# A change to a kernel

A Trainium2 kernel in Tile. Each change is traced through the code before it is run; then its result is given, and at the end why.

## The kernel

This version passes the check below.

~~~python
from contextlib import ExitStack
import numpy as np
import concourse.bass as bass
import concourse.tile as tile
from concourse import mybir
from concourse._compat import with_exitstack
F32 = mybir.dt.float32
AF = mybir.ActivationFunctionType
ALU = mybir.AluOpType
PSUM = bass.MemoryType.PSUM
DRAM = bass.MemoryType.DRAM
P = 128
C = 64
W = 128
HH = W // 2
N = 512
SEQ = N // W
NCH = W // SEQ
NS = 16
NQ = 4
NG = 4
NTAP = 4
EPS = 1e-5
LAG = 4
GPS = (2, 5, 9, 12, 15)
@with_exitstack
def tile_mamba2d_then_resblock(ctx: ExitStack, tc: tile.TileContext, x, par, gn, p_w, o_w, new_p, bn, cst, out):
    nc = tc.nc
    B = x.shape[0]
    FREE = HH * W
    NT = FREE // N
    const = ctx.enter_context(tc.tile_pool(name="const", bufs=1))
    dram = ctx.enter_context(tc.tile_pool(name="dram", bufs=1, space=DRAM))
    x1_d = dram.tile([B, P, FREE], F32, name="x1_d")
    c1_d = dram.tile([B, P, FREE], F32, name="c1_d")
    c2_d = dram.tile([B, P, FREE], F32, name="c2_d")
    w2_d = dram.tile([P, 2, 3, P], F32, name="w2_d")
    st1_d = dram.tile([P, B, NT, 6], F32, name="st1_d")
    def load(shape, src, name):
        t = const.tile(shape, F32, name=name)
        nc.sync.dma_start(out=t, in_=src)
        return t
    gmat = load([P, P], cst["gmat"], "gmat")
    gnw = load([P, 1], gn[0], "gnw")
    gnb = load([P, 1], gn[1], "gnb")
    bnp = [load([P, 1], v, f"bn{i}") for i, v in enumerate(bn)]
    w1 = const.tile([P, 2, 3, P], F32, name="w1")
    fold = const.tile([P, 32], F32, name="fold")
    wt = []
    with tc.tile_pool(name="prep", bufs=2) as prep, tc.tile_pool(name="prep_ps", bufs=2, space=PSUM) as prep_ps:
        ident = prep.tile([P, P], F32, name="ident", bufs=1)
        nc.sync.dma_start(out=ident, in_=cst["ident"])
        iv = ident.rearrange("p (c n) -> p n c", n=4)
        nc.vector.tensor_add(fold, iv[:, 0, :], iv[:, 1, :])
        nc.vector.tensor_add(fold, fold, iv[:, 2, :])
        nc.vector.tensor_add(fold, fold, iv[:, 3, :])
        for o, p in enumerate(par):
            inw = prep.tile([P, 2 * P], F32, name="inw")
            for hf in range(2):
                nc.sync.dma_start(out=inw[hf * C : (hf + 1) * C, :], in_=p["in_wT"])
            cw = prep.tile([P, NTAP, P], F32, name="cw")
            nc.scalar.dma_start(out=cw, in_=p["conv_wT"].partition_broadcast(P))
            wc = const.tile([P, 2, NTAP, P], F32, name=f"wc{o}")
            wz = const.tile([P, 2, P], F32, name=f"wz{o}")
            nc.vector.memset(wc, 0.0)
            nc.vector.memset(wz, 0.0)
            for hf in range(2):
                h = slice(hf * C, (hf + 1) * C)
                for j in range(NTAP):
                    nc.vector.tensor_mul(wc[h, hf, j, :], inw[h, 0:P], cw[h, j, :])
                nc.vector.tensor_copy(wz[h, hf, :], inw[h, P : 2 * P])
            xpr = prep.tile([4, P], F32, name="xpr")
            nc.sync.dma_start(out=xpr, in_=p["xp_w"][0:4, :])
            dtw = prep.tile([4, P], F32, name="dtw")
            nc.sync.dma_start(out=dtw, in_=p["dt_wT"])
            wd_ps = prep_ps.tile([P, P], F32, name="wd_ps")
            nc.tensor.matmul(wd_ps, xpr, dtw, start=True, stop=True)
            wd = const.tile([P, P], F32, name=f"wd{o}")
            nc.vector.tensor_copy(wd, wd_ps)
            xpT = const.tile([P, 4 + 2 * NS], F32, name=f"xpT{o}")
            nc.scalar.dma_start(out=xpT, in_=p["xp_wT"])
            wb = const.tile([P, NG, 32, 4], F32, name=f"wb{o}")
            for g in range(NG):
                nc.vector.tensor_copy(
                    wb[:, g], xpT[:, 4 + 4 * g : 8 + 4 * g].unsqueeze(1).to_broadcast([P, 32, 4])
                )
            A = const.tile([P, NQ, NG], F32, name=f"A{o}")
            av = p["A_log"].rearrange("(q c) (g n) -> q g c n", c=32, n=4)
            with nc.allow_non_contiguous_dma(reason="a few hundred elements, once"):
                for q in range(NQ):
                    for g in range(NG):
                        nc.scalar.dma_start(out=A[:, q, g : g + 1], in_=av[q, g].unsqueeze(2))
            nc.scalar.activation(A, A, AF.Exp)
            nc.vector.tensor_scalar(A, A, -1.0, None, ALU.mult)
            owT = prep.tile([P, C], F32, name="owT")
            nc.scalar.dma_start(out=owT, in_=p["out_wT"])
            wo = const.tile([P, 2, C], F32, name=f"wo{o}")
            for hf in range(2):
                nc.vector.tensor_scalar(wo[:, hf, :], owT, 0.25, None, ALU.mult)
            dcol = prep.tile([P, 1], F32, name="dcol")
            nc.sync.dma_start(out=dcol, in_=p["D"])
            dg = const.tile([P, P], F32, name=f"dg{o}")
            nc.vector.tensor_scalar(dg, ident, dcol, None, ALU.mult)
            wt.append(
                dict(
                    wc=wc, wz=wz, wd=wd, wb=wb.rearrange("p g c n -> p (g c n)"), wbc=xpT[:, 4:], A=A, wo=wo,
                    conv_b=load([P, 1], p["conv_b"], f"conv_b{o}"),
                    dt_b=load([P, 1], p["dt_b"], f"dt_b{o}"),
                    dg=dg,
                )
            )
        NPAR = p_w.shape[0]
        npb = prep.tile([P, NPAR], F32, name="npb", bufs=1)
        nc.sync.dma_start(out=npb, in_=new_p.partition_broadcast(P))
        osc = prep.tile([P, 1], F32, name="osc", bufs=1)
        nc.vector.memset(osc, 1.0)
        nc.vector.tensor_copy(osc[C:P, :], npb[C:P, NPAR - 1 : NPAR])
        wacc = prep.tile([P, 9, C], F32, name="wacc", bufs=1)
        wflat = wacc.rearrange("p k c -> p (k c)")
        nc.scalar.dma_start(out=wflat, in_=o_w)
        nc.vector.tensor_scalar(wflat, wflat, osc, None, ALU.mult)
        PB = 8
        for i0 in range(0, NPAR, PB):
            pt = prep.tile([P, PB, 9 * C], F32, name="pt")
            nc.sync.dma_start(out=pt, in_=p_w[i0 : i0 + PB].rearrange("i p f -> p i f"))
            for i in range(PB):
                nc.vector.scalar_tensor_tensor(
                    wflat, pt[:, i, :], npb[:, i0 + i : i0 + i + 1], wflat, ALU.mult, ALU.add
                )
        w2s = prep.tile([P, 2, 3, P], F32, name="w2s", bufs=1)
        for k, w in enumerate((w1, w2s)):
            nc.vector.memset(w, 0.0)
            for blk in range(2):
                for e in range(2):
                    for m in range(2):
                        kh = 2 * blk - e - m + 1
                        if 0 <= kh < 3:
                            nc.sync.dma_start(
                                out=w[e * C : (e + 1) * C, blk, :, m * C : (m + 1) * C],
                                in_=wacc[k * C : (k + 1) * C, 3 * kh : 3 * kh + 3, :],
                            )
        nc.sync.dma_start(out=w2_d, in_=w2s)
    def pooled(small, ps, mv, mat, tag):
        mean_ps, var_ps = ps
        nc.tensor.matmul(mean_ps, mat, mv[:, 0:1], start=True, stop=True)
        mean = small.tile([P, 1], F32, name=f"m_{tag}", tag="mean")
        nc.vector.tensor_copy(mean, mean_ps)
        dev = small.tile([P, 1], F32, name=f"d_{tag}", tag="dev")
        nc.vector.tensor_sub(dev, mv[:, 0:1], mean)
        v = small.tile([P, 1], F32, name=f"v_{tag}", tag="v")
        nc.vector.scalar_tensor_tensor(v, dev, dev, mv[:, 1:2], ALU.mult, ALU.add)
        nc.tensor.matmul(var_ps, mat, v, start=True, stop=True)
        ve = small.tile([P, 1], F32, name=f"ve_{tag}", tag="ve")
        nc.vector.tensor_scalar(ve, var_ps, EPS, None, ALU.add)
        sq = small.tile([P, 1], F32, name=f"sq_{tag}", tag="sq")
        nc.scalar.activation(sq, ve, AF.Sqrt)
        r = small.tile([P, 1], F32, name=f"r_{tag}", tag="r")
        nc.vector.reciprocal(r, sq)
        t = small.tile([P, 1], F32, name=f"t_{tag}", tag="t")
        nc.vector.tensor_mul(t, r, r)
        nc.vector.tensor_mul(t, t, ve)
        nc.vector.tensor_scalar(t, t, -0.5, 1.5, ALU.mult, ALU.add)
        nc.vector.tensor_mul(r, r, t)
        return mean, r
    def affine(small, mean, r, w, b, tag):
        s = small.tile([P, 1], F32, name=f"s_{tag}", tag="s")
        nc.vector.tensor_mul(s, r, w)
        t = small.tile([P, 1], F32, name=f"b_{tag}", tag="b")
        nc.vector.tensor_mul(t, mean, s)
        nc.vector.tensor_sub(t, b, t)
        return s, t
    with ExitStack() as st:
        big = st.enter_context(tc.tile_pool(name="big", bufs=1))
        rep = st.enter_context(tc.tile_pool(name="rep", bufs=2))
        unit = st.enter_context(tc.tile_pool(name="unit", bufs=8))
        work = st.enter_context(tc.tile_pool(name="work", bufs=2))
        small = st.enter_context(tc.tile_pool(name="small", bufs=2))
        scratch = st.enter_context(tc.tile_pool(name="scratch", bufs=2, space=DRAM))
        psa = st.enter_context(tc.tile_pool(name="psa", bufs=1, space=PSUM))
        psm = st.enter_context(tc.tile_pool(name="psm", bufs=1, space=PSUM))
        xt = big.tile([P, HH, W], F32, name="xt")
        xp = big.tile([P, HH, W], F32, name="xp")
        strips = []
        for k in range(2):
            strip = big.tile([P, SEQ + 1, W + 2], F32, name=f"strip{k}")
            nc.vector.memset(strip, 0.0)
            strips.append(strip)
        zeros = big.tile([P, 2, SEQ], F32, name="zeros")
        nc.vector.memset(zeros, 0.0)
        def load_image(b):
            xb = x[b].rearrange("p (h w) -> p h w", w=W)
            RB = HH // 8
            for k in range(8):
                nc.sync.dma_start(out=xt[:, k * RB : (k + 1) * RB, :], in_=xb[:, k * RB : (k + 1) * RB, :])
        def project(ps, lhsT, g, s, start, stop):
            ps = ps.rearrange("p (q t) -> p q t", t=W)
            if g["o"] == 0:
                hf, r = divmod(SEQ * g["i"], HH)
                lo, hi = max(s, 0), W + min(s, 0)
                nc.tensor.matmul(
                    ps[:, :, lo:hi], lhsT[hf], xt[:, r : r + SEQ, lo - s : hi - s], start=start, stop=stop
                )
                return
            for hf in range(2):
                lo, hi = max(hf * HH + s, 0), min((hf + 1) * HH + s, W)
                nc.tensor.matmul(
                    ps[:, :, lo:hi], lhsT[hf], g["xc"][:, :, lo - s - hf * HH : hi - s - hf * HH],
                    start=start and hf == 0, stop=stop and hf == 1, skip_group_check=True,
                )
        def prepare(g, before):
            w = wt[g["o"]]
            if g["o"] == 1:
                g["xc"] = work.tile([P, SEQ, HH], F32, name="xc", bufs=1)
                i = SEQ * g["i"]
                nc.scalar.copy(g["xc"], xt.rearrange("p h w -> p w h")[:, i : i + SEQ, :])
            yield
            cp = psm.tile([P, 2, N], F32, name="cp", tag="pt")
            for d in range(2):
                for s in range(NTAP):
                    j = NTAP - 1 - s
                    project(
                        cp[:, d, :], [w["wc"][:, 0, j, :], w["wc"][:, 1, j, :]], g,
                        s if d == 0 else -s, s == 0, s == NTAP - 1,
                    )
                    if s % 2:
                        yield
            u = work.tile([P, 2, N], F32, name="u")
            nc.scalar.activation(u, cp, AF.Silu, bias=w["conv_b"])
            if before is not None:
                nc.scalar.activation(before["sz"], before["sz"], AF.Silu)
            g["u"] = u
            yield
            dp = psm.tile([P, 2, N], F32, name="dp", tag="pt")
            for d in range(2):
                nc.tensor.matmul(dp[:, d, :], w["wd"], u[:, d, :], start=True, stop=True)
            yield
            nc.scalar.activation(dp, dp, AF.Softplus, bias=w["dt_b"])
            yield
            dd = g["dd"] = scratch.tile([2, 2, 32, NQ, N], F32, name="dd")
            def keep(k, v):
                for q in range(NQ):
                    nc.sync.dma_start(
                        out=dd[k, :, :, q, :].rearrange("d c t -> c d t"), in_=v[32 * q : 32 * (q + 1)]
                    )
            du = work.tile([P, 2, N], F32, name="du", tag="nat")
            nc.vector.tensor_mul(du, dp, u)
            dl = work.tile([P, 2, N], F32, name="dl", tag="nat")
            nc.scalar.copy(dl, dp)
            keep(1, du)
            keep(0, dl)
            yield
            bp = psm.tile([P, 2, N], F32, name="bp", tag="pt")
            for d in range(2):
                nc.tensor.matmul(bp[0 : 2 * NS, d, :], w["wbc"], u[:, d, :], start=True, stop=True)
            replicate(g, 0, 0)
            yield
            bc = work.tile([2 * NS, 2, N], F32, name="bc", tag="nat")
            nc.scalar.copy(bc, bp[0 : 2 * NS])
            bd = scratch.tile([2 * NS, 2, N], F32, name="bd")
            nc.sync.dma_start(out=bd, in_=bc)
            g["bd"] = bd
            replicate(g, 1, 0)
            yield
            replicate(g, 0, 1)
            yield
            zp = psa.tile([P, N], F32, name="zp", tag="b")
            project(zp, [w["wz"][:, 0, :], w["wz"][:, 1, :]], g, 0, True, True)
            g["sz"] = work.tile([P, N], F32, name="sz")
            nc.scalar.copy(g["sz"], zp)
            replicate(g, 1, 1)
            yield
        def replicate(g, half, d):
            for k, what in enumerate(("dl", "du")):
                t = rep.tile([P, 2, N], F32, name=what, bufs=5)
                src = g["dd"][k, d, :, 2 * half : 2 * half + 2, :].rearrange("c q t -> c (q t)")
                nc.sync.dma_start(
                    out=t.rearrange("p q t -> p (q t)"), in_=src.unsqueeze(1).to_broadcast([32, 4, 2 * N])
                )
                g[what, half, d] = t
        def where(r):
            ng, k = divmod(r, 4)
            return k % 2, ng, k // 2
        def c_rows(g, ng):
            t = rep.tile([P, 2, N], F32, name="c", bufs=2)
            src = g["bd"][NS + 4 * ng : NS + 4 * ng + 4].rearrange("n d t -> n (d t)")
            nc.sync.dma_start(out=t.rearrange("p d t -> p (d t)"), in_=src.partition_broadcast(32))
            g["c", ng] = t
        def b_tile(g, r):
            half, ng, d = where(r)
            t = rep.tile([P, N], F32, name="bt", bufs=3)
            nc.sync.dma_start(out=t, in_=g["bd"][4 * ng : 4 * ng + 4, d, :].partition_broadcast(32))
            g["bt", r] = t
        def b_rows(g, r):
            half, ng, d = where(r)
            pb = psa.tile([P, N], F32, name="pb", tag="b")
            nc.tensor.matmul(pb, wt[g["o"]]["wb"][:, P * ng : P * (ng + 1)], g["u"][:, d, :], start=True, stop=True)
            g["pb"] = pb
        def decay(g, r):
            half, ng, d = where(r)
            dA = g["dA", r] = psa.tile([P, 2, SEQ, W], F32, name=f"dA{half}")
            t, edge = (slice(1, W), 0) if d == 0 else (slice(0, W - 1), W - 1)
            nc.scalar.copy(dA[:, :, :, edge], zeros)
            dl = g["dl", half, d].rearrange("p q (s t) -> p q s t", t=W)
            for j in range(2):
                nc.scalar.activation(
                    dA[:, j, :, t], dl[:, j, :, t], AF.Exp, scale=wt[g["o"]]["A"][:, 2 * half + j, ng : ng + 1]
                )
        def drive(g, r):
            half, ng, d = where(r)
            s = unit.tile([P, 2, N], F32, name="s")
            engine, b = (nc.gpsimd, g.pop(("bt", r))) if r in GPS else (nc.vector, g["pb"])
            engine.tensor_mul(s, g["du", half, d], b.unsqueeze(1).to_broadcast([P, 2, N]))
            g["s", r] = s
        def scan(g, r):
            half, ng, d = where(r)
            a = g.pop(("dA", r)).rearrange("p j s t -> p (j s t)")
            s = g["s", r].rearrange("p j t -> p (j t)")
            if d == 0:
                nc.vector.tensor_tensor_scan(s, a, s, 0.0, ALU.mult, ALU.add)
            else:
                nc.vector.tensor_tensor_scan(s[:, ::-1], a[:, ::-1], s[:, ::-1], 0.0, ALU.mult, ALU.add)
        def weigh(g, r):
            half, ng, d = where(r)
            s, c = g["s", r], g["c", ng][:, d, :]
            nc.gpsimd.tensor_mul(s, s, c.unsqueeze(1).to_broadcast([P, 2, N]))
        def skip(g):
            g["yp"] = psa.tile([P, N], F32, name="yp")
            for d in range(2):
                nc.tensor.matmul(
                    g["yp"], wt[g["o"]]["dg"], g["u"][:, d, :], start=d == 0, stop=False, skip_group_check=True
                )
        def add_up(g, r):
            for half in range(2):
                s = g.pop(("s", r + half))
                for j in range(2):
                    q = 2 * half + j
                    nc.tensor.matmul(
                        g["yp"][32 * q : 32 * (q + 1), :], fold, s[:, j, :], start=False, stop=r == UN - 2,
                        skip_group_check=True,
                    )
        def gate(g):
            g["y"] = work.tile([P, N], F32, name="y", tag="tok", bufs=3)
            nc.vector.tensor_mul(g["y"], g["yp"], g["sz"])
        def emit(g):
            o, i, w = g["o"], g["i"], wt[g["o"]]
            op = psm.tile([P, 2, N], F32, name="op", tag="pt")[:, 0, :]
            nc.tensor.matmul(op, w["wo"].rearrange("p h c -> p (h c)"), g["y"], start=True, stop=True)
            yield
            o3 = op.rearrange("p (q t) -> p q t", t=W)
            if o == 0:
                hf, r = divmod(SEQ * i, HH)
                hs = slice(hf * C, (hf + 1) * C)
                nc.scalar.copy(xp[hs, r : r + SEQ, :], o3[hs])
            else:
                for hf in range(2):
                    hs = slice(hf * C, (hf + 1) * C)
                    v = xp[hs, :, SEQ * i : SEQ * (i + 1)].rearrange("p h w -> p w h")
                    nc.vector.tensor_add(v, o3[hs, :, hf * HH : (hf + 1) * HH], v)
                if i == 0:
                    stats[g["b"]] = small.tile([P, NCH, 6], F32, name="gst", bufs=1)
                nc.vector.bn_stats(stats[g["b"]][:, i, :], xp[:, :, SEQ * i : SEQ * (i + 1)])
            yield
        def normalize(b, stt):
            xf = xp.rearrange("p h w -> p (h w)")
            mv = small.tile([P, 2], F32, name="gmv")
            nc.vector.bn_aggr(mv, stt)
            ps = psm.tile([P, 2, N], F32, name="gps", tag="pt")
            mean, r = pooled(small, [ps[:, j, 0:1] for j in range(2)], mv, gmat, "gn")
            s, t = affine(small, mean, r, gnw, gnb, "gn")
            yield
            for k in range(NT):
                c = slice(N * k, N * (k + 1))
                nc.scalar.activation(xf[:, c], xf[:, c], AF.Silu, bias=t, scale=s)
                xr = work.tile([P, N], F32, name="xr", tag="tok", bufs=3)
                nc.sync.dma_start(out=xr, in_=x[b][:, c])
                yield
                nc.gpsimd.tensor_add(xr, xr, xf[:, c])
                nc.sync.dma_start(out=x1_d[b][:, c], in_=xr)
                yield
        def strip_of(b, t, k):
            x1 = x1_d[b].rearrange("p (h w) -> p h w", w=W)
            strip = strips[k % 2]
            for e in range(2):
                es = slice(e * C, (e + 1) * C)
                rows = [2 * SEQ * t + 2 * j - e for j in range(SEQ + 1)]
                for hf in range(2):
                    js = [j for j, r in enumerate(rows) if hf * HH <= r < (hf + 1) * HH]
                    if js:
                        r = rows[js[0]] - hf * HH
                        nc.sync.dma_start(
                            out=strip[es, js[0] : js[-1] + 1, 1 : W + 1],
                            in_=x1[hf * C : (hf + 1) * C, r : r + 2 * len(js) - 1 : 2, :],
                        )
                if rows[0] < 0:
                    nc.vector.memset(strip[es, 0, :], 0.0)
                if rows[-1] >= W:
                    nc.vector.memset(strip[es, SEQ, :], 0.0)
        def conv1(b):
            order = [0, 1, 9, 2, 10, 3, 11, 4, 12, 5, 13, 6, 14, 7, 15, 8]
            strip_of(b, order[0], 0)
            st1 = small.tile([P, NT, 6], F32, name="st1", bufs=1)
            yield
            for k, t in enumerate(order):
                if k + 1 < NT:
                    strip_of(b, order[k + 1], k + 1)
                ps = psm.tile([P, 2, N], F32, name="cps", tag="pt")[:, 0, :]
                for kw in range(3):
                    for blk in range(2):
                        nc.tensor.matmul(
                            ps.rearrange("p (r w) -> p r w", w=W), w1[:, blk, kw, :],
                            strips[k % 2][:, blk : blk + SEQ, kw : kw + W],
                            start=(kw == 0 and blk == 0), stop=(kw == 2 and blk == 1),
                        )
                    yield
                cs = work.tile([P, N], F32, name="cs", tag="tok", bufs=3)
                nc.scalar.copy(cs, ps)
                nc.sync.dma_start(out=c1_d[b][:, t * N : (t + 1) * N], in_=cs)
                yield
                nc.vector.bn_stats(st1[:, t, :], cs)
                if k == NT - 1:
                    nc.sync.dma_start(out=st1_d[:, b], in_=st1)
                yield
        UN = 4 * NG
        PER = 2 * NCH
        PREP = (0, 1, 2, 3, 4, 5, 6, 8, 9, 10, 11, 12, 13)
        OUT = 12
        NORM = (5, 7)
        CONV = (14, 15, 0, 1, 2)
        gs = [dict(b=b, o=o, i=i) for b in range(B) for o in range(2) for i in range(NCH)]
        total = UN * len(gs)
        stats = {}
        pieces, norm, conv3, output = (iter(()) for _ in range(4))
        def at(s):
            return gs[s // UN], s % UN
        def fetch(s):
            if s < total and s % UN in GPS:
                b_tile(*at(s))
        def fetch_c(s):
            if s < total and s % 4 == 0:
                g, r = at(s)
                c_rows(g, where(r)[1])
        def ahead(r):
            return 2 if r == GPS[0] else 3
        with tc.manual_schedule():
            load_image(0)
            for _ in prepare(gs[0], None):
                pass
            fetch_c(0)
            fetch_c(4)
            for s in range(7):
                fetch(s)
            decay(*at(0))
            b_rows(*at(0))
            drive(*at(0))
            for s in range(total + UN):
                n, r = divmod(s, UN)
                live = n < len(gs)
                prev = gs[n - 1] if n else None
                if r == 0:
                    for _ in pieces:
                        pass
                    pieces = prepare(gs[n + 1], gs[n]) if n + 1 < len(gs) else iter(())
                if s + 1 < total:
                    decay(*at(s + 1))
                    if (s + 1) % UN not in GPS:
                        drive(*at(s + 1))
                for k in (2, 3):
                    if s + k < total and (s + k) % UN in GPS and ahead((s + k) % UN) == k:
                        drive(*at(s + k))
                if live:
                    scan(*at(s))
                    weigh(*at(s))
                if r == LAG - 1 and prev:
                    gate(prev)
                if s == total - 1:
                    nc.scalar.activation(gs[n]["sz"], gs[n]["sz"], AF.Silu)
                if s % 2 == 0 and s + 2 < total:
                    b_rows(*at(s + 2))
                if r in CONV and n % PER > 5 or r >= CONV[0] and n % PER == 5:
                    next(conv3, None)
                if r in PREP:
                    next(pieces, None)
                if r == LAG and live:
                    skip(gs[n])
                if s % 2 == 0 and LAG <= s < total + LAG:
                    add_up(*at(s - LAG))
                if r in NORM and n % PER:
                    next(norm, None)
                fetch(s + 7)
                fetch_c(s + 3)
                if r == OUT and prev:
                    if n % PER == 5:
                        next(conv3, None)
                    output = emit(prev)
                    next(output)
                elif r == OUT + 1:
                    next(output, None)
                    if n % PER == 0 and prev:
                        for _ in conv3:
                            pass
                        norm = normalize(prev["b"], stats.pop(prev["b"]))
                        next(norm)
                        conv3 = conv1(prev["b"])
                elif r == 8 and live and n % PER == PER - 2 and gs[n]["b"] + 1 < B:
                    load_image(gs[n]["b"] + 1)
            for _ in range(2 * 5):
                next(norm)
            next(conv3)
            for _ in range(NT):
                for _ in range(2):
                    next(norm, None)
                for _ in range(5):
                    next(conv3)
    with ExitStack() as st:
        big = st.enter_context(tc.tile_pool(name="big2", bufs=1))
        stage = st.enter_context(tc.tile_pool(name="stage", bufs=3))
        small = st.enter_context(tc.tile_pool(name="small2", bufs=1))
        psm = st.enter_context(tc.tile_pool(name="psm2", bufs=1, space=PSUM))
        psw = st.enter_context(tc.tile_pool(name="psw2", bufs=3, space=PSUM))
        w2 = big.tile([P, 2, 3, P], F32, name="w2")
        nc.sync.dma_start(out=w2, in_=w2_d)
        bmat = small.tile([P, P], F32, name="bmat")
        nc.sync.dma_start(out=bmat, in_=cst["bmat"])
        st1 = small.tile([P, B, NT, 6], F32, name="st1")
        nc.sync.dma_start(out=st1, in_=st1_d)
        mv = small.tile([P, 2], F32, name="mv1")
        nc.vector.bn_aggr(mv, st1.rearrange("p b t s -> p (b t s)"))
        pps = psm.tile([P, 4], F32, name="pps")
        mean, r = pooled(small, [pps[:, 0:1], pps[:, 1:2]], mv, bmat, "bn1")
        s, t = affine(small, mean, r, bnp[0], bnp[1], "bn1")
        xps = []
        for k in range(2):
            xp = big.tile([P, HH + 1, W + 2], F32, name=f"xp{k}")
            nc.vector.memset(xp, 0.0)
            xps.append(xp)
        st2 = small.tile([P, B, NT, 6], F32, name="st2")
        RB = HH // 4
        for b in range(B):
            xp = xps[b % 2]
            cb = c1_d[b].rearrange("p (h w) -> p h w", w=W)
            for k in range(0, HH + 1, RB):
                ct = stage.tile([P, RB, W], F32, name="ct")
                for e in range(2):
                    es = slice(e * C, (e + 1) * C)
                    lo, hi = max(k, e), min(k + RB, HH + e)
                    if lo < hi:
                        nc.scalar.dma_start(out=ct[es, lo - k : hi - k, :], in_=cb[es, lo - e : hi - e, :])
                        if k == 0 or k == HH:
                            nc.scalar.activation(
                                xp[es, lo:hi, 1 : W + 1], ct[es, lo - k : hi - k, :], AF.Relu, bias=t[es], scale=s[es]
                            )
                if 0 < k < HH:
                    nc.scalar.activation(xp[:, k : k + RB, 1 : W + 1], ct, AF.Relu, bias=t, scale=s)
            c2v = c2_d[b].rearrange("(v c) (j e w) -> v c j e w", c=C, e=2, w=W)
            for k in range(0, NT, 2):
                ps = psw.tile([P, 2, N], F32, name="cps")
                for j in range(2):
                    for kw in range(3):
                        for blk in range(2):
                            r = SEQ * (k + j) + blk
                            nc.tensor.matmul(
                                ps[:, j, :].rearrange("p (r w) -> p r w", w=W), w2[:, blk, kw, :],
                                xp[:, r : r + SEQ, kw : kw + W],
                                start=(kw == 0 and blk == 0), stop=(kw == 2 and blk == 1),
                            )
                    nc.vector.bn_stats(st2[:, b, k + j, :], ps[:, j, :])
                cs = stage.tile([P, 2 * N], F32, name="cs")
                nc.scalar.copy(cs, ps.rearrange("p j n -> p (j n)"))
                hf, j0 = divmod(SEQ * k, HH // 2)
                for e in range(2):
                    nc.sync.dma_start(
                        out=c2v[hf, :, j0 : j0 + 2 * SEQ, e, :],
                        in_=cs[e * C : (e + 1) * C].rearrange("p (j w) -> p j w", w=W),
                    )
        mv2 = small.tile([P, 2], F32, name="mv2")
        nc.vector.bn_aggr(mv2, st2.rearrange("p b t s -> p (b t s)"))
        mean, r = pooled(small, [pps[:, 2:3], pps[:, 3:4]], mv2, bmat, "bn2")
        s, t = affine(small, mean, r, bnp[2], bnp[3], "bn2")
        CH = 2048
        for b in range(B):
            for k in range(0, FREE, CH):
                cc = stage.tile([P, CH], F32, name="cc")
                nc.sync.dma_start(out=cc, in_=c2_d[b, :, k : k + CH])
                xx = stage.tile([P, CH], F32, name="xx")
                nc.scalar.dma_start(out=xx, in_=x1_d[b, :, k : k + CH])
                nc.vector.scalar_tensor_tensor(cc, cc, s, xx, ALU.mult, ALU.add)
                nc.scalar.activation(cc, cc, AF.Relu, bias=t)
                nc.gpsimd.dma_start(out=out[b, :, k : k + CH], in_=cc)
def _constants():
    p = np.arange(P)
    sel = np.zeros((4, 2 * NS, 2 * NS), np.float32)
    sel[[0, 2, 3]] = np.eye(2 * NS)
    c = p % C
    gmat = np.where(c[:, None] // 16 == c[None, :] // 16, 1.0 / 32, 0.0).astype(np.float32)
    bmat = np.where(c[:, None] == c[None, :], 0.5, 0.0).astype(np.float32)
    return {"sel": sel.reshape(P, 2 * NS), "ident": np.eye(P, dtype=np.float32), "gmat": gmat, "bmat": bmat}
def kernel(**inputs):
    import concourse.bacc as bacc
    from concourse.bass_utils import run_bass_kernel_spmd as run
    inputs = {k: np.asarray(v) for k, v in inputs.items()}
    nc = bacc.Bacc("TRN2", target_bir_lowering=False, num_devices=1)
    arrays = {}
    def give(name, a):
        a = np.ascontiguousarray(a)
        arrays[name] = a
        return nc.dram_tensor(name, a.shape, mybir.dt.from_np(a.dtype), kind="ExternalInput").ap()
    def twice(v):
        return np.concatenate([v, v]).reshape(P, 1)
    x = inputs["x"]
    B = x.shape[0]
    xh = give("x_h", x.reshape(B, C, 2, HH, W).transpose(0, 2, 1, 3, 4).reshape(B, P, HH * W))
    par = []
    for o in ("row", "col"):
        g = {k: inputs[f"L0_conv_{o}_{k}"] for k in ("in_w", "conv_w", "conv_b", "xp_w", "dt_w", "dt_b", "A_log", "D", "out_w")}
        laid = {
            "in_wT": g["in_w"].T,
            "conv_wT": g["conv_w"][:, 0, :].T,
            "conv_b": g["conv_b"].reshape(P, 1),
            "xp_w": g["xp_w"],
            "xp_wT": g["xp_w"].T,
            "dt_wT": g["dt_w"].T,
            "dt_b": g["dt_b"].reshape(P, 1),
            "A_log": g["A_log"],
            "D": g["D"].reshape(P, 1),
            "out_wT": g["out_w"].T,
        }
        par.append({k: give(f"{o}_{k}", v) for k, v in laid.items()})
    gn = [give(f"gn_{k}", twice(inputs[f"L0_conv_gn_{k}"])) for k in ("w", "b")]
    pw = inputs["L1_conv_P_weight"]
    p_w = give("p_w", pw.reshape(-1, 2, C, C, 9).transpose(0, 1, 3, 4, 2).reshape(-1, P, 9 * C))
    o_w = give("o_w", inputs["L1_conv_origin_weight"].reshape(2, C, C, 9).transpose(0, 2, 3, 1).reshape(P, 9 * C))
    new_p = give("new_p", inputs["L1_conv_new_param"])
    bn = [give(f"{k}", twice(inputs[f"L1_conv_{k}"])) for k in ("bn1_gamma", "bn1_beta", "bn2_gamma", "bn2_beta")]
    cst = {k: give(f"cst_{k}", v) for k, v in _constants().items()}
    out = nc.dram_tensor("out_0", (B, P, HH * W), F32, kind="ExternalOutput").ap()
    with tile.TileContext(nc) as tc:
        tile_mamba2d_then_resblock(tc, xh, par, gn, p_w, o_w, new_p, bn, cst, out)
    r = run(nc, [arrays], core_ids=[0])
    got = r.results[0]["out_0"]
    return np.ascontiguousarray(got.reshape(B, 2, C, HH, W).transpose(0, 2, 1, 3, 4).reshape(B, C, W, W))
~~~

## The check

Each version is built for the chip and then run in the instruction-level simulator with its race detector on. The run must end, and the outputs must be finite and agree with the reference within bounds. A version can fail by a data race, a semaphore race, a deadlock, NaN or inf, wrong values, a read of memory that it has not written, or a refusal by the build. The simulator fills memory that was never written with NaN and refuses most reads of bytes that still belong to an earlier tile. Tile gives a tile its slot at its first write; tiles of one tag take their slots in the order in which the code first writes them, while other ready work may be reordered; a deadlock over slots is found when the kernel is built. The race detector takes semaphore waits and drains, with what follows from them, as order. Queue order serves between TensorE's matmuls and transposes, except in the row-tile case below; on another engine it does not order a compute instruction's write after an earlier compute instruction's read, whatever the distance. It also counts as data races, when nothing orders them, two engines on one PSUM bank and 32-partition quadrant, reads included; two matmuls from different row tiles of one tiling mode into one bank and quadrant; and two Pool instructions in which different Q7 cores both read or both write the same 16 partitions, the cores being counted from each operand's start partition. A wait on an engine's compute instruction covers its earlier compute instructions. Most reads of SBUF or PSUM bytes last written under another tensor's name are refused, padding included.

## Change 1, to the kernel above

~~~diff
--- before.py
+++ after.py
@@ -257,7 +257,7 @@
             bc = work.tile([2 * NS, 2, N], F32, name="bc", tag="nat")
             nc.scalar.copy(bc, bp[0 : 2 * NS])
             bd = scratch.tile([2 * NS, 2, N], F32, name="bd")
-            nc.sync.dma_start(out=bd, in_=bc)
+            nc.scalar.dma_start(out=bd, in_=bc)
             g["bd"] = bd
             replicate(g, 1, 0)
             yield
@@ -280,11 +280,12 @@
         def where(r):
             ng, k = divmod(r, 4)
             return k % 2, ng, k // 2
-        def c_rows(g, ng):
-            t = rep.tile([P, 2, N], F32, name="c", bufs=2)
-            src = g["bd"][NS + 4 * ng : NS + 4 * ng + 4].rearrange("n d t -> n (d t)")
-            nc.sync.dma_start(out=t.rearrange("p d t -> p (d t)"), in_=src.partition_broadcast(32))
-            g["c", ng] = t
+        def c_rows(g, r):
+            half, ng, d = where(r)
+            t = rep.tile([P, N], F32, name="c", bufs=5)
+            src = g["bd"][NS + 4 * ng : NS + 4 * ng + 4, d, :]
+            nc.sync.dma_start(out=t, in_=src.partition_broadcast(32))
+            g["c", ng, d] = t
         def b_tile(g, r):
             half, ng, d = where(r)
             t = rep.tile([P, N], F32, name="bt", bufs=3)
@@ -321,7 +322,7 @@
                 nc.vector.tensor_tensor_scan(s[:, ::-1], a[:, ::-1], s[:, ::-1], 0.0, ALU.mult, ALU.add)
         def weigh(g, r):
             half, ng, d = where(r)
-            s, c = g["s", r], g["c", ng][:, d, :]
+            s, c = g["s", r], g["c", ng, d]
             nc.gpsimd.tensor_mul(s, s, c.unsqueeze(1).to_broadcast([P, 2, N]))
         def skip(g):
             g["yp"] = psa.tile([P, N], F32, name="yp")
@@ -398,11 +399,10 @@
         def conv1(b):
             order = [0, 1, 9, 2, 10, 3, 11, 4, 12, 5, 13, 6, 14, 7, 15, 8]
             strip_of(b, order[0], 0)
+            strip_of(b, order[1], 1)
             st1 = small.tile([P, NT, 6], F32, name="st1", bufs=1)
             yield
             for k, t in enumerate(order):
-                if k + 1 < NT:
-                    strip_of(b, order[k + 1], k + 1)
                 ps = psm.tile([P, 2, N], F32, name="cps", tag="pt")[:, 0, :]
                 for kw in range(3):
                     for blk in range(2):
@@ -417,6 +417,8 @@
                 nc.sync.dma_start(out=c1_d[b][:, t * N : (t + 1) * N], in_=cs)
                 yield
                 nc.vector.bn_stats(st1[:, t, :], cs)
+                if k + 2 < NT:
+                    strip_of(b, order[k + 2], k + 2)
                 if k == NT - 1:
                     nc.sync.dma_start(out=st1_d[:, b], in_=st1)
                 yield
@@ -433,21 +435,19 @@
         def at(s):
             return gs[s // UN], s % UN
         def fetch(s):
-            if s < total and s % UN in GPS:
-                b_tile(*at(s))
-        def fetch_c(s):
-            if s < total and s % 4 == 0:
-                g, r = at(s)
-                c_rows(g, where(r)[1])
+            for k in range(8):
+                r = (s + k) % UN
+                if s + k < total and r in GPS and k == (6 if r == GPS[0] else 4 if r == GPS[1] else 7):
+                    b_tile(*at(s + k))
+                if s + k < total and r % 2 == 0 and k == (4 if r < 4 else 5):
+                    c_rows(*at(s + k))
         def ahead(r):
             return 2 if r == GPS[0] else 3
         with tc.manual_schedule():
             load_image(0)
             for _ in prepare(gs[0], None):
                 pass
-            fetch_c(0)
-            fetch_c(4)
-            for s in range(7):
+            for s in range(-6, 0):
                 fetch(s)
             decay(*at(0))
             b_rows(*at(0))
@@ -486,8 +486,7 @@
                     add_up(*at(s - LAG))
                 if r in NORM and n % PER:
                     next(norm, None)
-                fetch(s + 7)
-                fetch_c(s + 3)
+                fetch(s)
                 if r == OUT and prev:
                     if n % PER == 5:
                         next(conv3, None)
~~~

### Trace

1. The hunks in order.
- H1: the store of `bc` to the DRAM tile `bd` moves from the `nc.sync` queue to the `nc.scalar` queue.
- H2: `c_rows` now loads one direction: tag `c`, shape `[P, N]`, `bufs=5`, key `("c", ng, d)`. Before it was `[P, 2, N]`, `bufs=2`.
- H3: `weigh` reads `g["c", ng, d]`.
- H4, H5: `conv1` loads both strips before the loop, and strip k+2 after `bn_stats` of trip k. Touches `strip0`, `strip1`, `x1_d`.
- H6: one `fetch(s)` with per-unit lead k for `bt` (`bufs=3`) and `c`.
- H7: prologue `range(-6, 0)` replaces `fetch_c(0)`, `fetch_c(4)`, `range(7)`.
- H8: loop calls `fetch(s)`.

2. H1. Plain fp32 copy SBUF to DRAM, no cast. The Trainium skill, DMA: Bandwidth & Descriptors, states that a DMA issued from ACT is HWDGE like one from SP, so the operand is legal. Its neighbour before is `nc.scalar.copy(bc, bp[0 : 2 * NS])`, its producer. Readers of `bd` on the sync queue depend on the tile `bd`, and Tile emits that wait.

3. Space. `c` goes from 2 × 4096 = 8192 bytes per partition to 5 × 2048 = 10240, a growth of 2 KiB. A rough sum of `big` (about 69 KiB), `rep` (40 + 6 + 10), `unit` 32, `work` (about 27) and `const` (about 22) is near 206 KiB. That is within 5 KiB of 208, so bytes follow.
- big: 32768 × 2 + 2 × 2600 (padded 2624) + 32 = 70816.
- rep: 20480 × 2 + 6144 + 10240 = 57344. unit: 32768.
- work: xc 1024, u 8192, nat 8192, sz 4096, tok 6144 = 27648.
- small: gst 768, st1 384, gmv and nine `[P, 1]` tags at 64 each 640 = 1792.
- const: gmat 512, six columns 192, w1 3072, fold 128 = 3904. Per orientation: wc 4096, wz 1024, wd 512, xpT 160, wb 2048, A 64, wo 512, dg 512, two columns 64 = 8992, twice 17984. Sum 21888.
- Total 212256 against about 212,800, about 208 KiB. It fits by about 550 bytes, given padding to 32 bytes. The limit is stated only as about 208 KiB, so this is a thin margin.

4. When does `bd` of the next group exist? `prepare` yields after: xc (1), four conv pieces (2 to 5), u (6), dp (7), softplus (8), keep (9), bp (10), `bc`/`bd` (11). `PREP` is (0,1,2,3,4,5,6,8,9,10,11,12,13), so piece 11 runs at r = 11, before `fetch(s)` in the same trip. Earliest next-group fetches: `c` for r = 0 with k = 4 at step 12; r = 2 at step 14; r = 4 with k = 5 at step 15; `bt` for r = 2 with k = 6 at step 12; r = 5 with k = 4 at step 1; r = 9 with k = 7 at step 2. All are at or after step 12, so `g["bd"]` is set and written.

5. Prologue, s = -6 to -1. Can s + k be negative, giving `gs[-1]` with no `bd`?
- `bt`: k = 7 gives s + k in 1..6, where r would need to be 9, 12 or 15: none. k = 6 gives 0..5: r = 2 at s = -4. k = 4 gives -2..3: r = 14, 15, 0..3; r = 15 needs k = 7, so none. r = 5 comes at s = 1.
- `c`: k = 4 with r < 4: r = 0 at s = -4, r = 2 at s = -2; negative sums give r = 14, 15, not below 4. k = 5 gives -1..4: r = 15 is odd, r = 4 at s = -1.
No negative index is used. Unit 6 comes at s = 1.

6. Keys of `c`. `where(r)` gives ng = r // 4, d = (r % 4) // 2, so units r and r+1 (r even) share one tile. r = 0 gives (0,0), r = 2 gives (0,1), r = 14 gives (3,1). Source `bd[NS + 4 ng : NS + 4 ng + 4, d, :]`, shape [4, 512], broadcast 32 times, gives partition p row p % 4, as before. `weigh` broadcasts `[P, N]` to `[P, 2, N]`. Values are those of the old `[:, d, :]`.

7. Slots of `c`. Fetch steps: unit 0 at -4, 2 at -2, 4 at -1, 6 at 1, 8 at 3, 10 at 5, 12 at 7, 14 at 9, 16 at 12, 18 at 14, 20 at 15. The tile of unit u is last read by `weigh(u+1)` at step u+1. The sixth tile, unit 10 at step 5, needs unit 0's slot, last read at step 1. Unit 20 at step 15 needs unit 10's, read at step 11. Every release precedes the fetch in code order, so no cycle forms.

8. Slots and timing of `bt`. Fetches: unit 2 at -4, 5 at 1, 9 at 2, 12 at 5, 15 at 8, 18 at 12. `drive` pops them at step u - ahead: 0, 2, 6, 9, 12, 16. Each fetch precedes its pop; unit 5 is fetched at the end of step 1 and popped at 2. With 3 slots: unit 12 (step 5) takes unit 2's, read at 0; unit 15 (step 8) takes unit 5's, read at 2; unit 18 (step 12) takes unit 9's, read at 6. The guard `s + k < total` covers the last group.

9. Strips against `x1_d`. `normalize` starts at n % PER = 0, r = 13. `NORM` gives two calls per group from n % PER = 1, and two calls write one chunk of 4 rows in both halves. By group 5, r = 7, chunks 0 to 4 are issued: rows 0..19 and 64..83. The first `next(conv3)` at group 5, r = 12 loads t = 0 (rows -1..8) and t = 1 (rows 7..16). Both are written. Trip k starts at group 5 + k, r = 14, and its fifth piece runs at group 6 + k, r = 2, when chunks 0..4 + k exist (local rows to 4k + 19). It loads `order[k+2]`:
- k = 0: t = 9, rows 71..80, local up to 16; have 19.
- k = 1: t = 2, to row 24; have 23. Recheck: rows for e = 0 are 16, 18, 20, 22, 24. Row 24 lies in chunk 6.

10. Checking that count. Chunk c is stored at group c + 1, r = 7. Trip 1's fifth piece: calls at group 5 r = 14, 15, group 6 r = 0, 1, 2 are trip 0. Calls at group 6 r = 14, 15, group 7 r = 0, 1, 2 are trip 1. At group 7, r = 2, groups 1 to 6 have stored chunks 0..5, rows 0..23. Chunk 6 is stored at group 7, r = 7. The old code loaded t = 2 at the start of trip 2, group 7, r = 14, after that store. So the new load of `order[3]` = 2 reads row 24 of `x1_d[b]`, partitions 0..63, five steps before `nc.sync.dma_start(out=x1_d[b][:, c], in_=xr)` writes it in code order. Tile orders the later store after the read.

11. The tail, for the last image and for B = 1. `range(2 * 5)` stores chunks 0..4. Trip k follows two `next(norm)` calls, so chunks 0..5 + k exist: trip 1 has rows to 27 and is safe. The fault of step 10 therefore needs B ≥ 2. The batch size is not printed; `load_image(gs[n]["b"] + 1)` and the interleaved `conv3` schedule serve that case.

12. Strip reuse. Strip k+2 overwrites `strips[k % 2]` after trip k's six matmuls, a write after read that Tile tracks. `k + 2 < NT` ends at k = 13, loading `order[15]`.

13. Weighing. The early read of row 24 of `x1_d[0]` is certain on every schedule with more than one image. Those DRAM bytes were never written, so the DMA is either refused as an unwritten read or carries NaN into `strip1`, through conv1, the batch statistics and every output. A DMA of never-written DRAM most likely copies the NaN fill, and NaN shows at the matmul or the output. A space refusal is possible but step 3 fits. The forecast is failure by NaN, with the refused read close behind.

Verdict before the run: it produces NaN or inf (chance of passing: 6 in 100).

### Result

The version produced NaN or inf.

~~~text
NonfiniteError: x1_d_60 has 8192 nan elements, 20%
~~~

## Trying a fix

Step 10 found this: the `strip_of` of tile 2, moved to trip 1's fifth piece, reads row 24 of `x1_d` before chunk 6 is stored. Its `e = 0` read has 64 × 5 × 128 = 40960 elements; one row is 8192, the message's 20%. Trips 3, 5, 7 and 9 repeat it.

~~~diff
--- before.py
+++ after.py
@@ -477,5 +477,5 @@
                 if s % 2 == 0 and s + 2 < total:
                     b_rows(*at(s + 2))
-                if r in CONV and n % PER > 5 or r >= CONV[0] and n % PER == 5:
+                if r in CONV and n % PER > 6 or r >= CONV[0] and n % PER == 6:
                     next(conv3, None)
                 if r in PREP:
@@ -489,5 +489,5 @@
                 fetch(s)
                 if r == OUT and prev:
-                    if n % PER == 5:
+                    if n % PER == 6:
                         next(conv3, None)
                     output = emit(prev)
~~~

Starting `conv1` one group later leaves chunks 0 to 5 + k stored at trip k's fifth piece, local rows to 4k + 23. Tiles 2 to 6 need rows 24, 32, 40, 48 and 56 and have 27, 35, 43, 51 and 59; the upper tiles fit too. The sixteen trips end at group 22, below `PER` = 32. No space or slot count changes. The remaining risk is a race or wrong value that the NaN hid. Chance of passing: 88 in 100.

The patched version passed the check.

The run confirms that every strip row is now stored before its load; the patched version was not run on a chip. The patch cures the fault: it delays the interleaved `conv1` by one group and keeps the two-trip prefetch. All sixteen trips stay interleaved. The text before the run gives `PER` as 32; `NCH` is 32 and `PER = 2 * NCH` is 64, and group 22 is below that too. `NORM` is another place: both its calls would have to come before r = 2. The two hunks were tested only together.

## Why change 1 failed

Tile takes its dependencies from the accesses in the order in which they are traced: a read traced before its producing store gets no wait on it; only the later store is ordered, after the read. The original kernel loaded this strip at r = 14, after the store at r = 7. A chip would copy stale DRAM bytes into `strip1` and spoil conv1 and its batch statistics (not run).

The trace in hindsight. Steps 9 and 10 decided it, and their counts hold: chunk 6 is stored five steps after trip 1's load.

Step 13 is false in "NaN shows at the matmul or the output": the message names the source of the strip load.

Step 11 left the batch size open; the failure shows more than one image. Step 13 guessed between NaN and a refused read; the message settles NaN. The space doubt of step 3 is settled, since both the failing and the patched version were built and ran.

To carry over. When a prefetch is moved earlier in a hand-interleaved schedule whose producer is another generator, list for each trip the highest row it reads, halo row included, against the rows whose stores are already traced at that step. Do this for the interleaved path and the tail path separately, since here only the interleaved one fell short.
